# A change to a kernel

A Trainium2 kernel in raw Bass. Each change is traced through the code before it is run; then its result is given, and at the end why.

## The inputs

From the reference program:

~~~python
kernel_name = 'mk_xattn_ffn_d1_seqx_r4_8e2e26'
~~~

The reference program's inputs, by name, type and shape:

~~~text
x: float32 [4, 512, 256]
ctx_768: float32 [4, 512, 192]
L0_xattn_Wq: float32 [256, 256]
L0_xattn_bq: float32 [256]
L0_xattn_Wk: float32 [192, 256]
L0_xattn_bk: float32 [256]
L0_xattn_Wv: float32 [192, 256]
L0_xattn_bv: float32 [256]
L0_ffn_Wr: float32 [8, 256]
L0_ffn_W1: float32 [8, 1024, 256]
L0_ffn_b1: float32 [8, 1024]
L0_ffn_W2: float32 [8, 256, 1024]
L0_ffn_b2: float32 [8, 256]
~~~

## The kernel

This version passes the check below. Parts that the changes do not touch are left out, as marked.

~~~python
# ... lines 1 to 4 stand in the diff
F16 = mybir.dt.float16
BF16 = mybir.dt.bfloat16
I32 = mybir.dt.int32
ALU = mybir.AluOpType
ACT = mybir.ActivationFunctionType
AX = mybir.AxisListType
P = 128
B, LQ, D = 4, 512, 256
LK, TXT = 512, 192
E, M = 8, 1024
EPS = 1e-5
SCALE = float(D) ** -0.5
QT = LQ // P
KT = LK // P
NT = B * QT
DC = D // P
MC = M // P
TXT2 = TXT - P
N = NT * P
ROW = D + 4
# ... lines 25 to 27 left out
UNITS = 2 * E
RING = 3
EARLY = 9
EARLY_STEPS = 2 * LQ // TR
XR = 6
YR = 4
# ... lines 34 to 39 stand in the diff
STAGES = 6
LOW_ORDER = (1, 0, 3, 2, 4, 5, 7, 6, 8, 9, 11, 10, 13, 12, 15, 14)
HIGH_ON_SCALAR = (1, 3, 5, 7, 9, 11, 13, 12, 15, 14)
SCALE_AT = {(0, "begin"): 0, (0, "middle"): 1, (0, "end"): 2, (1, "middle"): 3, (1, "end"): 4,
            (2, "middle"): 5, (2, "end"): 6, (3, "begin"): 7}
WARMING = 60
VW = 2
def projection_order():
    def steps(name, b, count):
        return [(name, b, k) for k in range(count)]
    def sums(b, hook):
        return steps("sum", SCALE_AT[b, hook], 1) if (b, hook) in SCALE_AT else []
    order = steps("a", 0, 1) + steps("u", 0, 1) + steps("v", 0, VW) + steps("xt", 0, DC) + steps("q", 0, DC)
    for b in range(B):
        order += sums(b, "begin")
        if b:
            order += steps("x2t", b - 1, DC) + steps("logits", b - 1, 1)
        order += sums(b, "middle")
        if b + 1 < B:
            order += steps("xt", b + 1, DC)
            order += steps("v", b + 1, VW) + steps("q", b + 1, DC) + sums(b, "end")
# ... lines 61 to 67 left out
def build(nc, x, ctxT, WqT, bq, WkT, Wv, WrT, W1T, b1, W2T, b2, rows, out):
    uses = projection_order()
    with ExitStack() as ctx:
        def psum(name, shape, dt=F32):
            return ctx.enter_context(nc.psum_tensor(name, shape, dt))
        def sem(name):
            return ctx.enter_context(nc.semaphore(name))
        def sb(name, shape, dt=F32, scope=ctx):
            return scope.enter_context(nc.sbuf_tensor(name, shape, dt))
        w1h = sb("w1h", [P, E, DC * M], F16)
        w1l = sb("w1l", [P, E, DC * M], F16)
        w2h = sb("w2h", [P, E, MC * D], F16)
        w2l = sb("w2l", [P, E, MC * D], F16)
# ... lines 81 to 90 stand in the diff
        tile_no = sb("tile_no", [P, TILES])
# ... lines 92 to 99 stand in the diff
        undo = sb("undo", [P, E])
        warm = sb("warm", [P, 2])
        base = sb("base", [P, E])
        nextrow = sb("nextrow", [P, B + 1, E])
        expert_of = sb("expert_of", [P, TILES], I32)
        row_of = sb("row_of", [P, TILES], I32)
# ... lines 106 to 108 left out
        meta = sb("meta", [P, XR, ROW - D])
# ... lines 110 to 113 left out
        (wq_sb, wk_sb, wv_sb), (xs,) = again_as(
            [("wq_sb", [P, DC, D]), ("wk_sb", [P, DC, D]), ("wv_sb", [P, 2, D])],
            [("xs", [P, XR, 2, DC, TR], F16)])
        (staged,), (g, b2_sb, gh, gl) = again_as(
            [("staged", [P, RING, DC * M])],
            [("g", [P, 2, MC, TR]), ("b2_sb", [P, E, D]), ("gh", [P, 2, MC, TR], F16), ("gl", [P, 2, MC, TR], F16)])
        (probs,), (y2,) = again_as([("probs", [P, 2, LK])], [("y2", [P, YR, D])])
        (probsT,), (y1, again, gates, _) = again_as(
            [("probsT", [P, 2, KT, P])],
            [("y1", [P, 2, D]), ("again", [P, TILES]), ("gates", [P, YR, 3]), ("rest", [P, 2 * D - TILES - 3 * YR])])
        wr_sb = sb("wr_sb", [P, DC, E])
        bq_sb = sb("bq_sb", [P, DC])
        fold = sb("fold", [P, DC, D])
        fold_bias = sb("fold_bias", [P, 2])
        b1q = sb("b1q", [P, E, MC])
        x_sb = sb("x_sb", [P, 2, QT, D])
        ctx_sb = sb("ctx_sb", [P, 2, LK])
        xn = w2h[:, E - 1, :].bitcast(F32).rearrange("p (q d) -> p q d", q=QT)
        normT = sb("normT", [P, DC, LQ])
        qT = sb("qT", [P, DC, LQ])
        v_sb = sb("v_sb", [P, KT, D])
        xn2 = [xn, xn, xn, v_sb[:]]
        send = [sb(f"send{k}", [P, QT, ROW]) for k in range(2)]
        send_half = [a[:, :, 0:D].bitcast(F16).rearrange("p q (h d) -> p q h d", h=2) for a in send]
        stats = sb("stats", [P, 2, NT, 6])
        mv = sb("mv", [P, 2, NT, 2])
        vare = sb("vare", [P, 2, NT])
        rstd = sb("rstd", [P, 2, NT])
        negmax = sb("negmax", [P, NT])
# ... lines 143 to 156 stand in the diff
        early_space = wq_sb[:].rearrange("p c n -> p (c n)")
        late_space = ctx_sb[:].rearrange("p c n -> p (c n)")
        late_space_2 = qT[:].rearrange("p c n -> p (c n)")
        proj = [psum(f"proj{i}", [P, 512]) for i in range(2)]
# ... lines 161 to 168 left out
        wr_in = sem("wr_in")
# ... lines 170 to 179 left out
        proj_full = sem("proj_full")
        proj_free = [sem(f"proj_free{i}") for i in range(2)]
# ... lines 182 to 192 left out
        t_full = sem("t_full")
        pt_ready = sem("pt_ready")
# ... lines 195 to 204 stand in the diff
        scale_ready = sem("scale_ready")
        high_pool = sem("high_pool")
# ... lines 207 to 222 left out
        rows_low = sem("rows_low")
# ... lines 224 to 227 left out
        def bank_of(*use):
            return proj[uses[use] % 2]
# ... lines 230 to 245 left out
        def _(sp):
# ... lines 247 to 270 left out
            sp.dma_start(wr_sb[:], WrT.rearrange("(c p) n -> p c n", p=P)).then_inc(wr_in, 16)
# ... lines 272 to 290 left out
            def load_rows(t):
# ... lines 292 to 294 left out
                sp.dma_start_transpose(xs[:, t % XR].rearrange("p h c n -> p (h c) n"),
                                       rows_half[bass.ds(first, TR), 0:2 * D]).then_inc(xs_in[t % XR], 16)
                sp.dma_start(meta[:, t % XR, :], rows[bass.ds(first, TR), D:ROW]).then_inc(meta_in[t % XR], 16)
# ... lines 298 to 300 left out
            sp.wait_ge(proj_full, uses["q", B - 1, DC - 1] + 1)
# ... lines 302 to 306 left out
            for i in range(2):
                sp.wait_ge(sent[i], 16 * NT)
# ... lines 309 to 312 left out
        @block.gpsimd
        def _(pool):
# ... lines 315 to 321 stand in the diff
            nc.gpsimd.memset(fresh[:], 1.0)
            nc.gpsimd.memset(warm[:], 0.0)
            pool.wait_ge(prep, 3)
            nc.gpsimd.affine_select(out=ident[:], in_=ident[:], compare_op=ALU.not_equal, fill=1.0, base=0,
                                    pattern=[[-1, P]], channel_multiplier=1)
            nc.gpsimd.affine_select(out=before[:], in_=ones[:], compare_op=ALU.is_gt, fill=0.0, base=0,
# ... lines 328 to 334 stand in the diff
            nc.gpsimd.iota(lane[:], pattern=[[0, 1]], base=0, channel_multiplier=1, **exact)
            nc.gpsimd.iota(send[0][:, 0, D + 3:D + 4].bitcast(I32), pattern=[[0, 1]], base=N, channel_multiplier=1)
            nc.gpsimd.iota(base[:], pattern=[[REGION, E]], base=TR, channel_multiplier=0, **exact).then_inc(consts, 1)
            def rsqrt(which, b, var, done):
                pool.wait_ge(var, b + 1)
                nc.gpsimd.tensor_tensor(rstd[:, which, b * QT:(b + 1) * QT], vare[:, which, b * QT:(b + 1) * QT],
                                        half[:, b * QT:(b + 1) * QT], ALU.pow).then_inc(done, 1)
            def high(u):
# ... lines 343 to 355 stand in the diff
            pool.wait_ge(consts, 1)
            rsqrt(0, 0, ln_var, ln_rstd)
            for e in range(E):
                pool.dma_start(rows[e * REGION:e * REGION + TR, :], send[0][:, 0, :]).then_inc(zeros_set, 16)
            pool.dma_start(out[N:N + TR, :], send[0][:, 0, 0:D]).then_inc(spare_set, 16)
# ... lines 361 to 368 left out
            rsqrt(1, 1, ln2_var, ln2_rstd)
            split_low(1)
# ... lines 371 to 379 stand in the diff
            rsqrt(1, 3, ln2_var, ln2_rstd)
            pool.wait_ge(stored, 16 * (B - 2))
            pool.wait_ge(spare_set, 16)
            def scatter(t):
# ... lines 384 to 387 left out
                pool.indirect_dma_start(out=out, out_offset=bass.IndirectOffsetOnAxis(ap=meta[:, t % XR, 3:4].bitcast(I32), axis=0),
                                        in_=y2[:, t % YR, :], in_offset=None, compute_op=ALU.add).then_inc(added, 16)
            def mark(t):
# ... lines 391 to 397 left out
                nc.gpsimd.tensor_scalar(gates[:, v, 0:1], choice, rank, fresh[:, t:t + 1], ALU.is_equal,
                                        ALU.mult).then_inc(marked, 1)
                pool.wait_ge(marked, t * 3 + 1)
                nc.gpsimd.tensor_scalar(gates[:, v, 1:2], gates[:, v, 0:1], fresh[:, t:t + 1], second, ALU.subtract,
                                        ALU.mult).then_inc(marked, 1)
                pool.wait_ge(marked, t * 3 + 2)
                nc.gpsimd.tensor_scalar(gates[:, v, 2:3], gates[:, v, 0:1], first, gates[:, v, 1:2], ALU.mult,
                                        ALU.subtract).then_inc(marked, 1)
            mark(0)
            mark(1)
# ... lines 408 to 413 stand in the diff
                if t + 2 < TILES:
                    mark(t + 2)
                scatter(t)
                if 1 <= t < 3:
                    send_rows(B - 1, t - 1)
        @block.tensor
        def _(pe):
# ... lines 421 to 423 left out
            def begin(use):
                n = uses[use]
                if n >= 2:
                    pe.wait_ge(proj_free[n % 2], n // 2)
                return proj[n % 2]
            def taken(use):
                pe.wait_ge(proj_free[uses[use] % 2], uses[use] // 2 + 1)
            def fold_keys():
                pe.wait_ge(wqk_in, 32)
                bank = begin(("a", 0, 0))
                for c in range(DC):
                    for k in range(DC):
                        i = nc.tensor.matmul(bank[:, c * D:(c + 1) * D], wq_sb[:, k, c * P:(c + 1) * P], wk_sb[:, k, :],
                                             start=(k == 0), stop=(k == DC - 1))
                i.then_inc(proj_full, 1)
                pe.wait_ge(bq_in, 16)
                bank = begin(("u", 0, 0))
                for c in range(2):
                    for k in range(DC):
                        i = nc.tensor.matmul(bank[:, c:c + 1], wk_sb[:, k, c * P:(c + 1) * P], bq_sb[:, k:k + 1],
                                             start=(k == 0), stop=(k == DC - 1))
                i.then_inc(proj_full, 1)
            def values(b):
                pe.wait_ge(ctx_in, 32 * (b + 1))
                for v in range(VW):
                    bank = begin(("v", b, v))
# ... lines 450 to 454 left out
                    i.then_inc(proj_full, 1)
            def turn_rows(name, b, src):
                for c in range(DC):
                    bank = begin((name, b, c))
                    for q in range(QT):
                        i = nc.tensor.transpose(bank[:, q * P:(q + 1) * P], src[:, q, c * P:(c + 1) * P], ident[:])
                    i.then_inc(proj_full, 1)
# ... lines 462 to 464 left out
            def queries(b):
                taken(("xt", b, 0))
                taken(("xt", b, 1))
                for c in range(DC):
                    bank = begin(("q", b, c))
# ... lines 470 to 472 left out
                    i.then_inc(proj_full, 1)
# ... lines 474 to 492 left out
            def attend(b, q):
# ... lines 494 to 497 left out
                for k in range(KT):
                    i = nc.tensor.matmul(o_ps[n % 2][:, 0:D], probsT[:, n % 2, k, :], v_sb[:, k, :],
                                         start=(k == 0), stop=(k == KT - 1))
                i.then_inc(o_full, 1)
            def turn_normal(b):
                pe.wait_ge(xn2_ready, b + 1)
                turn_rows("x2t", b, xn2[b])
            def logits(b):
                bank = begin(("logits", b, 0))
                taken(("x2t", b, 0))
                taken(("x2t", b, 1))
                for q in range(QT):
                    for c in range(DC):
                        i = nc.tensor.matmul(bank[:, q * E:(q + 1) * E], normT[:, c, q * P:(q + 1) * P],
                                             wr_sb[:, c, :], start=(c == 0), stop=(c == DC - 1))
                i.then_inc(proj_full, 1)
            def ranks(b):
                bank = begin(("rank", b, 0))
                pe.wait_ge(chosen_ready, b + 1)
                m = chosen[:].rearrange("p q e -> p (q e)")
                n = QT * E
                nc.tensor.matmul(bank[:, 0:n], before[:], m, start=True, stop=False, skip_group_check=True)
                for k in range(1, QT):
                    nc.tensor.matmul(bank[:, k * E:n], ones[:], m[:, 0:n - k * E], start=False, stop=False,
                                     skip_group_check=True)
                for k in range(QT):
                    i = nc.tensor.matmul(bank[:, n:n + E], ones[:], m[:, k * E:(k + 1) * E], start=False,
                                         stop=(k == QT - 1), skip_group_check=True)
                i.then_inc(proj_full, 1)
            def add_all(b, hook):
                if (b, hook) not in SCALE_AT:
                    return
# ... lines 530 to 537 stand in the diff
            values(0)
            pe.wait_ge(consts, 1)
            turn_x(0)
# ... lines 541 to 547 stand in the diff
                scores(b, 0)
                scores(b, 1)
                add_all(b, "begin")
                if b:
# ... lines 552 to 557 stand in the diff
                attend(b, 0)
# ... lines 559 to 567 left out
                if not last:
                    values(b + 1)
                    queries(b + 1)
                    add_all(b, "end")
                    if b:
                        ranks(b - 1)
            pe.wait_ge(tables_ready, 1)
            def expert(t):
                return pe.value_load(expert_of[0:1, t:t + 1], min_val=0, max_val=E - 1)
            def first_weight(w, c, m, e):
                at = c * M + m * P
                return w[:, bass.ds(e, 1), at:at + P].rearrange("p a n -> p (a n)")
            def second_weight(w, m, e):
                return w[:, bass.ds(e, 1), m * D:(m + 1) * D].rearrange("p a n -> p (a n)")
# ... lines 582 to 599 left out
            def second(t, m, e):
                if m == 0:
                    if t < 2:
                        pe.wait_ge(x2_ready, NT - 1 + t)
# ... lines 604 to 607 left out
                for k, (l, w) in enumerate(((gh, w2h), (gh, w2l), (gl, w2h))):
                    i = nc.tensor.matmul(y_ps[t % 2][:, 0:D], l[:, t % 2, m, :], second_weight(w, m, e),
# ... lines 610 to 612 left out
            pe.wait_ge(low_ready, UNITS)
            e_of = {0: expert(0), 1: expert(1)}
            for step in range(TILES * MC + MC + LAG):
# ... lines 616 to 620 left out
                if first:
# ... lines 622 to 634 stand in the diff
                        pe.wait_ge(tables_ready, 2)
# ... lines 636 to 639 left out
        def _(act):
# ... lines 641 to 644 left out
            def take(use, out_ap, in_ap, bias=None, scale=1.0):
                n = uses[use]
                act.wait_ge(proj_full, n + 1)
                if bias is None:
                    nc.scalar.activation(out_ap, in_ap, ACT.Copy, scale=scale).then_inc(proj_free[n % 2], 1)
                else:
                    nc.scalar.activation(out_ap, in_ap, ACT.Identity, bias=bias, scale=scale).then_inc(proj_free[n % 2], 1)
            def soft(b, q):
# ... lines 653 to 656 left out
                nc.scalar.activation(probs[:, n % 2, :], s_ps[n % 2][:, 0:LK], ACT.Exp, bias=negmax[:, n:n + 1],
# ... lines 658 to 665 left out
            def square(u):
# ... lines 667 to 669 left out
                nc.scalar.activation(junk, stage(u), ACT.Square, accum_out=sq[:, u, 0:1]).then_inc(squared, 1)
            def high(u):
                act.wait_ge(scale_ready, u // 2 + 1)
                if u == 13:
                    act.wait_ge(squared, UNITS)
# ... lines 675 to 681 stand in the diff
                act.wait_ge(xn2_ready, b + 1)
                if b >= 2:
                    act.wait_ge(sent[b % 2], 32 * QT * (b // 2))
                if b == 0:
# ... lines 686 to 694 stand in the diff
                for v in range(VW):
                    take(("v", b, v), *value_tile(b, v))
            def queries(b):
                for c in range(DC):
                    take(("q", b, c), qT[:, c, :], bank_of("q", b, c)[:, 0:LQ], bias=fold_bias[:, c:c + 1])
# ... lines 700 to 702 left out
            def store(b):
# ... lines 704 to 706 left out
                act.dma_start(out[b * LQ:(b + 1) * LQ, :].rearrange("(t p) d -> p t d", p=P),
                              x_sb[:, b % 2, :, :]).then_inc(stored, 16)
            def take_logits(b):
                take(("logits", b, 0), lg[:].rearrange("p a b -> p (a b)"), bank_of("logits", b, 0)[:, 0:QT * E])
            def exp_table():
                nc.scalar.activation(warm[:, 1:2], warm[:, 0:1], ACT.Exp).then_inc(warmed, 1)
            act.wait_ge(consts, 1)
            exp_table()
            take(("a", 0, 0), fold[:].rearrange("p c n -> p (c n)"), bank_of("a", 0, 0)[:], scale=SCALE)
            take(("u", 0, 0), fold_bias[:], bank_of("u", 0, 0)[:, 0:2], scale=SCALE)
            act.wait_ge(proj_free[0], 1)
            act.wait_ge(proj_free[1], 1)
# ... lines 719 to 729 left out
            def logits_half(b):
                soft(b, 2)
# ... lines 732 to 739 stand in the diff
            square(2)
# ... lines 741 to 758 left out
            soft(1, 3)
# ... lines 760 to 765 stand in the diff
            take(("v", 2, 0), *value_tile(2, 0))
# ... lines 767 to 775 left out
            soft(2, 3)
# ... lines 777 to 782 stand in the diff
            take(("v", 3, 0), *value_tile(3, 0))
# ... lines 784 to 794 left out
            soft(3, 3)
# ... lines 796 to 801 stand in the diff
            gelu_table()
            act.wait_ge(warmed, 2)
            act.wait_ge(tables_ready, 1)
            def gelus(t, s, e):
                act.wait_ge(h_full, t * QUARTERS + (s + 1))
                for m in range(s * MQ, (s + 1) * MQ):
                    i = nc.scalar.activation(g[:, t % 2, m, :], h_ps[s][:, (m % MQ) * TR:(m % MQ + 1) * TR], ACT.Gelu,
                                             bias=b1_sb[:, bass.ds(e, 1), m:m + 1].rearrange("p a n -> p (a n)"),
                                             scale=down[:, bass.ds(e * 2, 1), 0:1].rearrange("p a n -> p (a n)").bitcast(F32))
                i.then_inc(g_ready, 1)
            def weigh(t):
# ... lines 813 to 816 left out
                nc.scalar.activation(y2[:, t % YR, :], y1[:, t % 2, :], ACT.Copy, scale=gates[:, t % YR, 2:3]).then_inc(y_ready, 1)
            for t in range(TILES):
# ... lines 819 to 821 left out
                for s in range(QUARTERS):
# ... lines 823 to 836 stand in the diff
            weigh(TILES - 1)
        @block.vector
        def _(dve):
            links = [0]
            def link(ins):
                links[0] += 1
                ins.then_inc(chain, 1)
                dve.wait_ge(chain, links[0])
            def set_out():
# ... lines 846 to 852 stand in the diff
            def aggregate(which, b, ready, done):
# ... lines 854 to 858 left out
                nc.vector.tensor_scalar(vare[:, which, tiles], mv[:, which, tiles, 1], EPS, None, ALU.add).then_inc(done, 1)
            def normal(which, b, q, dst):
                n = QT * b + q
                return nc.vector.tensor_scalar(dst, x_sb[:, b % 2, q, :], mv[:, which, n, 0:1], rstd[:, which, n:n + 1],
                                               ALU.subtract, ALU.mult)
# ... lines 864 to 868 left out
            def ln1_apply(b):
                dve.wait_ge(ln_rstd, b + 1)
                if b:
# ... lines 872 to 878 stand in the diff
            def ln2_apply(b):
                dve.wait_ge(ln2_rstd, b + 1)
                if b == B - 1:
                    dve.wait_ge(o_full, NT)
                else:
                    dve.wait_ge(proj_full, uses["xt", b + 1, DC - 1] + 1)
                for q in range(QT):
                    i = normal(1, b, q, xn2[b][:, q, :])
                i.then_inc(xn2_ready, 1)
            def row_max(b, q):
                n = QT * b + q
                dve.wait_ge(s_full, n + 1)
                nc.vector.tensor_reduce(negmax[:, n:n + 1], s_ps[n % 2][:, 0:LK], AX.X, ALU.max,
                                        negate=True).then_inc(max_ready, 1)
            def invert(b, q):
                n = QT * b + q
                dve.wait_ge(p_ready, n + 1)
                nc.vector.reciprocal(rowinv[:, n:n + 1], rowsum[:, n:n + 1]).then_inc(inv_ready, 1)
            def residual(b, q):
# ... lines 898 to 900 left out
                nc.vector.scalar_tensor_tensor(out=x_sb[:, b % 2, q, :], in0=o_ps[n % 2][:, 0:D], scalar=rowinv[:, n:n + 1],
                                               in1=x_sb[:, b % 2, q, :], op0=ALU.mult, op1=ALU.add).then_inc(x2_ready, 1)
                dve.wait_ge(x2_ready, n + 1)
                nc.vector.bn_stats(stats[:, 1, n, :], x_sb[:, b % 2, q, :]).then_inc(stats2_ready, 1)
            def scale(b, hook):
                if (b, hook) not in SCALE_AT:
                    return
                e = SCALE_AT[b, hook]
# ... lines 909 to 921 stand in the diff
                if e == E - 1:
                    by_unit = down[:].rearrange("p (e k) c -> p e k c", k=2).bitcast(F32)
                    nc.vector.tensor_tensor(undo[:], by_unit[:, :, 0, 1], by_unit[:, :, 1, 0], ALU.mult)
            def low(u):
# ... lines 926 to 929 left out
                if u >= UNITS - 4:
                    dve.wait_ge(low_ready, LOW_ORDER.index(u))
# ... lines 932 to 959 stand in the diff
                if b >= 2:
                    dve.wait_ge(sent[b % 2], 32 * QT * (b // 2))
# ... lines 962 to 973 stand in the diff
                dve.wait_ge(proj_full, n + 1)
                ahead = nextrow[:, b, :].unsqueeze(1).to_broadcast([P, QT, E])
                link(nc.vector.tensor_tensor(next_at[:], bank[:, 0:QT * E].rearrange("p (q e) -> p q e", e=E), ahead, ALU.add))
                nc.vector.tensor_tensor(nextrow[:, b + 1, :], bank[:, QT * E:QT * E + E], nextrow[:, b, :],
                                        ALU.add).then_inc(proj_free[n % 2], 1)
# ... lines 979 to 985 stand in the diff
                at = 4 * E
                below = early_space[:, at:at + E * EARLY_STEPS].rearrange("p (e t) -> p e t", t=EARLY_STEPS)
                at += E * EARLY_STEPS
                product = early_space[:, at:at + n * E].rearrange("p (t e) -> p t e", e=E)
                at += n * E
                ended, mine, first_tile, offset, region = (early_space[:, at + k * n:at + (k + 1) * n] for k in range(5))
                def per_tile(a):
                    return a.unsqueeze(2).to_broadcast([P, n, E])
                def per_expert(a):
                    return a.unsqueeze(1).to_broadcast([P, n, E])
                link(nc.vector.scalar_tensor_tensor(out=count, in0=nextrow[:, B - 2, :], scalar=1.0 - TR, in1=base[:],
                                                    op0=ALU.add, op1=ALU.subtract))
                link(nc.vector.tensor_tensor(below, count.unsqueeze(2).to_broadcast([P, E, EARLY_STEPS]),
                                             steps[:, 0:EARLY_STEPS].unsqueeze(1).to_broadcast([P, E, EARLY_STEPS]), ALU.is_gt))
                link(nc.vector.tensor_reduce(tiles, below, AX.X, ALU.add))
                link(nc.vector.tensor_tensor_scan(last, tiles, none[:], 0.0, ALU.add, ALU.add))
                link(nc.vector.tensor_tensor(first, last, tiles, ALU.subtract))
                nc.vector.tensor_scalar(first, first, float(n), None, ALU.min)
                link(nc.vector.tensor_scalar(last, last, float(n), None, ALU.min))
                link(nc.vector.tensor_tensor(taken_early[:], last, first, ALU.subtract))
                link(nc.vector.tensor_tensor(product, per_tile(tile_no[:, 0:n]), per_expert(last), ALU.is_ge))
                link(nc.vector.tensor_reduce(ended, product, AX.X, ALU.add))
                link(nc.vector.tensor_scalar(mine, ended, float(E - 1), None, ALU.min))
                nc.vector.tensor_copy(expert_of[:, 0:n], mine)
                nc.vector.tensor_scalar(rank_of[:, 0:n], mine, -1.0, float(E), ALU.mult, ALU.add)
                link(nc.vector.tensor_tensor(product, per_tile(mine), per_expert(expert_no[:]), ALU.is_equal))
                link(nc.vector.tensor_tensor(product, product, per_expert(first), ALU.mult))
                link(nc.vector.tensor_reduce(first_tile, product, AX.X, ALU.add))
                link(nc.vector.tensor_tensor(offset, tile_no[:, 0:n], first_tile, ALU.subtract))
                link(nc.vector.tensor_scalar(offset, offset, float(TR), None, ALU.mult))
                link(nc.vector.tensor_scalar(region, mine, float(REGION), float(TR), ALU.mult, ALU.add))
                nc.vector.tensor_tensor(row_of[:, 0:n], offset, region, ALU.add).then_inc(tables_ready, 1)
# ... lines 1018 to 1049 left out
            def late_tables_3():
                link(nc.vector.tensor_tensor(product, belongs, per_expert(shift), ALU.mult))
                link(nc.vector.tensor_reduce(first_tile, product, AX.X, ALU.add))
                link(nc.vector.tensor_scalar(less_tile, less_tile, float(TR), None, ALU.subtract))
                link(nc.vector.tensor_tensor(offset, tile_no[:, 0:n_late], first_tile, ALU.subtract))
                link(nc.vector.tensor_scalar(offset, offset, float(TR), None, ALU.mult))
                link(nc.vector.tensor_tensor(start, offset, less_tile, ALU.min))
                link(nc.vector.tensor_scalar(region, mine, float(REGION), float(TR), ALU.mult, ALU.add))
                nc.vector.tensor_tensor(row_of[:, late], start, region, ALU.add)
                link(nc.vector.tensor_tensor(again[:, late], offset, start, ALU.subtract))
# ... lines 1060 to 1069 left out
            scale(b, "begin")
# ... lines 1071 to 1079 left out
            scale(b, "middle")
# ... lines 1081 to 1083 left out
            residual(b, 2)
            residual(b, 3)
# ... lines 1086 to 1104 stand in the diff
                invert(b, 1)
# ... lines 1106 to 1113 stand in the diff
                residual(b, 3)
                aggregate(1, b, stats2_ready, ln2_var)
# ... lines 1116 to 1138 stand in the diff
            low(15)
            residual(b, 3)
# ... lines 1141 to 1144 left out
            def split(t, s, e):
# ... lines 1146 to 1149 left out
                nc.vector.tensor_scalar(gh[:, u, m, :], g[:, u, m, :], by, None, ALU.mult).then_inc(g_high, 1)
                dve.wait_ge(g_high, t * HALVES + (s + 1))
                nc.vector.scalar_tensor_tensor(out=gl[:, u, m, :], in0=g[:, u, m, :], scalar=by, in1=gh[:, u, m, :],
                                               op0=ALU.mult, op1=ALU.subtract).then_inc(gs_ready, 1)
            def result(t, e):
                u = t % 2
                dve.wait_ge(y_full, t + 1)
                nc.vector.scalar_tensor_tensor(out=y1[:, u, :], in0=y_ps[u][:, 0:D], scalar=undo[:, bass.ds(e, 1)],
                                               in1=b2_sb[:, bass.ds(e, 1), :].rearrange("p a n -> p (a n)"),
                                               op0=ALU.mult, op1=ALU.add).then_inc(y_biased, 1)
            def begin_late(t):
# ... lines 1161 to 1170 stand in the diff
                    dve.wait_ge(b2_in, 16)
                if t >= 1:
# ... lines 1173 to 1197 stand in the diff
           L0_ffn_Wr, L0_ffn_W1, L0_ffn_b1, L0_ffn_W2, L0_ffn_b2):
    import numpy as np
    from concourse import bacc
    from concourse.bass_utils import run_bass_kernel_spmd
# ... lines 1202 to 1204 left out
    def with_bias(w, b):
        zeros = np.zeros((2 * P - TXT - 1, D), np.float32)
        return np.concatenate([np.asarray(w), np.asarray(b).reshape(1, D), zeros])
# ... lines 1208 to 1222 left out
    out = nc.dram_tensor("out", (N + TR, D), F32, kind="ExternalOutput").ap()
# ... lines 1224 to 1226 left out
    return r.results[0]["out"][:N].reshape(B, LQ, D)
~~~

## The check

Each version is built for the chip and then run in the instruction-level simulator with its race detector on. The run must end, and the outputs must be finite and agree with the reference within bounds. A version can fail by a data race, a semaphore race, a deadlock, NaN or inf, wrong values, a read of memory that it has not written, or a refusal by the build. The simulator fills memory that was never written with NaN and refuses most reads of bytes that still belong to an earlier tile.

## Change 1, to the kernel above

~~~diff
--- before.py
+++ after.py
@@ -1,4 +1,5 @@
 from contextlib import ExitStack
+import math
 import concourse.bass as bass
 from concourse import mybir
 F32 = mybir.dt.float32
@@ -34,6 +35,7 @@
 QUARTERS = 4
 MQ = MC // QUARTERS
 LAG = 2
+LOWEST = -3.0e38
 HALVES = 2
 MH = MC // HALVES
 STAGE_OF = (0, 1, 2, 3, 4, 5, 0, 1, 2, 4, 3, 5, 1, 4, 0, 2)
@@ -81,10 +83,10 @@
         ident = sb("ident", [P, P])
         before = sb("before", [P, P], BF16)
         ones = sb("ones", [P, P], BF16)
-        ones32 = sb("ones32", [P, P])
+        twos = sb("twos", [P, P])
+        wide = sb("wide", [P, P])
         half = sb("half", [P, NT])
         rank8 = sb("rank8", [P, QT, E])
-        token = sb("token", [P, NT], I32)
         lane = sb("lane", [P, 1])
         b1_sb = sb("b1_sb", [P, E, MC])
         steps = sb("steps", [P, N // TR])
@@ -92,8 +94,6 @@
         expert_no = sb("expert_no", [P, E])
         none = sb("none", [P, E])
         sq = sb("sq", [P, UNITS, 2])
-        total = sb("total", [P, UNITS, 2])
-        bound = sb("bound", [P, UNITS, 2])
         power = sb("power", [P, UNITS, 2], I32)
         up = sb("up", [P, UNITS, 2], I32)
         down = sb("down", [P, UNITS, 2], I32)
@@ -143,14 +143,13 @@
         rowsum = sb("rowsum", [P, NT])
         rowinv = sb("rowinv", [P, NT])
         lg = sb("lg", [P, QT, E])
-        ez = sb("ez", [P, QT, E])
-        less_top, first_at, first_one, others, second_at, second_one, next_at = (
+        less_top, picked, first_one, others, second_one, next_at = (
             sb(name, [P, QT, E]) for name in
-            ("less_top", "first_at", "first_one", "others", "second_at", "second_one", "next_at"))
+            ("less_top", "picked", "first_one", "others", "second_one", "next_at"))
         place_of = sb("place_of", [P, 2, QT, E])
-        top, second_exp, first8, second8, exp_sum, exp_inv = (
+        top, second_less, second_exp, first8, second8, exp_sum, euler = (
             sb(name, [P, QT]) for name in
-            ("top", "second_exp", "first8", "second8", "exp_sum", "exp_inv"))
+            ("top", "second_less", "second_exp", "first8", "second8", "exp_sum", "euler"))
         place_sum = sb("place_sum", [P, 2, QT])
         chosen = sb("chosen", [P, QT, E], BF16)
         place = sb("place", [P, B, 2, QT], I32)
@@ -195,10 +194,11 @@
         inv_ready = sem("inv_ready")
         o_full = sem("o_full")
         x2_ready = sem("x2_ready")
-        lz_ready = sem("lz_ready")
-        ez_ready = sem("ez_ready")
+        second_ready = sem("second_ready")
+        exp_ready = sem("exp_ready")
         chosen_ready = sem("chosen_ready")
-        gate_ready = sem("gate_ready")
+        gates_set = sem("gates_set")
+        places_set = sem("places_set")
         sent = [sem(f"sent{i}") for i in range(2)]
         staged_in = [sem(f"staged_in{i}") for i in range(STAGES)]
         squared = sem("squared")
@@ -315,7 +315,8 @@
             nc.gpsimd.memset(ones[:], 1.0).then_inc(prep, 1)
             nc.gpsimd.memset(ident[:], 0.0).then_inc(prep, 1)
             nc.gpsimd.memset(send[0][:], 0.0).then_inc(prep, 1)
-            nc.gpsimd.memset(ones32[:], 1.0)
+            nc.gpsimd.memset(twos[:], 2.0)
+            nc.gpsimd.memset(wide[:], 4.0 * D)
             nc.gpsimd.memset(half[:], -0.5)
             nc.gpsimd.memset(none[:], 0.0)
             nc.gpsimd.memset(sq[:], 0.0)
@@ -328,7 +329,7 @@
                                     pattern=[[1, P]], channel_multiplier=-1)
             exact = dict(allow_small_or_imprecise_dtypes=True)
             nc.gpsimd.iota(rank8[:], pattern=[[0, QT], [-1, E]], base=E, channel_multiplier=0, **exact)
-            nc.gpsimd.iota(token[:], pattern=[[P, NT]], base=0, channel_multiplier=1)
+            nc.gpsimd.memset(euler[:], math.e)
             nc.gpsimd.iota(steps[:], pattern=[[TR, N // TR]], base=0, channel_multiplier=0, **exact)
             nc.gpsimd.iota(tile_no[:], pattern=[[1, TILES]], base=0, channel_multiplier=0, **exact)
             nc.gpsimd.iota(expert_no[:], pattern=[[1, E]], base=0, channel_multiplier=0, **exact)
@@ -343,13 +344,20 @@
                 pool.wait_ge(scale_ready, u // 2 + 1)
                 nc.gpsimd.tensor_scalar(unit_tiles(u)[0], stage(u), up[:, u, 0:1].bitcast(F32), None,
                                         ALU.mult).then_inc(high_pool, 1)
+            def second_exps(b):
+                pool.wait_ge(second_ready, b + 1)
+                pool.wait_ge(gates_set, b)
+                nc.gpsimd.tensor_tensor(second_exp[:], euler[:], second_less[:], ALU.pow).then_inc(exp_ready, 1)
             def split_low(b):
                 pool.wait_ge(rows_high, b + 1)
+                nc.gpsimd.iota(send[b % 2][:, :, D + 3:D + 4].bitcast(I32), pattern=[[P, QT], [0, 1]], base=b * LQ,
+                               channel_multiplier=1).then_inc(rows_low, 1)
                 half = send_half[b % 2]
                 nc.gpsimd.tensor_tensor(half[:, :, 1, :], xn2[b], half[:, :, 0, :], ALU.subtract).then_inc(rows_low, 1)
             def send_rows(b, k):
-                pool.wait_ge(gate_ready, b + 1)
-                pool.wait_ge(rows_low, b + 1)
+                pool.wait_ge(gates_set, b + 1)
+                pool.wait_ge(places_set, b + 1)
+                pool.wait_ge(rows_low, 2 * b + 2)
                 for q in range(QT):
                     pool.indirect_dma_start(out=rows, out_offset=bass.IndirectOffsetOnAxis(ap=place[:, b, k, q:q + 1], axis=0),
                                             in_=send[b % 2][:, q, :], in_offset=None).then_inc(sent[b % 2], 16)
@@ -371,9 +379,9 @@
             high(8)
             send_rows(0, 0)
             rsqrt(0, 3, ln_var, ln_rstd)
+            send_rows(0, 1)
             high(10)
             rsqrt(1, 2, ln2_var, ln2_rstd)
-            send_rows(0, 1)
             split_low(2)
             send_rows(1, 0)
             send_rows(1, 1)
@@ -408,6 +416,7 @@
             send_rows(B - 2, 0)
             send_rows(B - 2, 1)
             split_low(B - 1)
+            second_exps(B - 1)
             for t in range(TILES):
                 if t == EARLY:
                     pool.wait_ge(stored, 16 * B)
@@ -530,8 +539,11 @@
                 e = SCALE_AT[b, hook]
                 pe.wait_ge(squared, 2 * e + 2)
                 bank = begin(("sum", e, 0))
-                nc.tensor.matmul(bank[:, 0:4], ones32[:], sq[:, 2 * e:2 * e + 2, :].rearrange("p u k -> p (u k)"),
-                                 start=True, stop=True).then_inc(proj_full, 1)
+                nc.tensor.matmul(bank[:, 0:4], twos[:], sq[:, 2 * e:2 * e + 2, :].rearrange("p u k -> p (u k)"),
+                                 start=True, stop=False, skip_group_check=True)
+                bounds = bank[:, 0:4].rearrange("p (u k) -> p u k", k=2)
+                nc.tensor.matmul(bounds[:, :, 1], wide[:], sq[:, 2 * e:2 * e + 2, 0],
+                                 start=False, stop=True, skip_group_check=True).then_inc(proj_full, 1)
             fold_keys()
             pe.wait_ge(wv_in, 16)
             pe.wait_ge(pad_set, 2)
@@ -541,7 +553,6 @@
             pe.wait_ge(proj_free[0], 1)
             pe.wait_ge(proj_free[1], 1)
             queries(0)
-            pe.wait_ge(wr_in, 16)
             pe.wait_ge(b1q_ready, 1)
             for b in range(B):
                 last = b == B - 1
@@ -552,6 +563,8 @@
                     turn_normal(b - 1)
                 turn_probs(b, 0)
                 scores(b, 2)
+                if b == 1:
+                    pe.wait_ge(wr_in, 16)
                 if b:
                     logits(b - 1)
                 turn_probs(b, 1)
@@ -622,13 +635,13 @@
                     if m == 0:
                         pe.wait_ge(xs_in[t % XR], rows_landed(t))
                     hidden(t, m, e_of[t])
+                if (t, m) == (0, 4):
+                    ranks(B - 2)
+                if (t, m) == (0, 6):
+                    turn_normal(B - 1)
                 if (t, m) == (1, 2):
-                    ranks(B - 2)
-                if (t, m) == (1, 6):
-                    turn_normal(B - 1)
-                if (t, m) == (2, 2):
                     logits(B - 1)
-                if (t, m) == (4, 2):
+                if (t, m) == (2, 4):
                     ranks(B - 1)
                 if m == MC // 2 and t + 2 < TILES:
                     if t + 2 == EARLY:
@@ -675,7 +688,7 @@
                 if u in (12, 14):
                     act.wait_ge(low_ready, lows_to(10))
                 if u == UNITS - 1:
-                    act.wait_ge(rows_low, B - 1)
+                    act.wait_ge(rows_low, 2 * B - 2)
                 nc.scalar.activation(unit_tiles(u)[0], stage(u), ACT.Copy,
                                      scale=up[:, u, 0:1].bitcast(F32)).then_inc(high_scalar, 1)
             def rows_hi(b):
@@ -686,9 +699,11 @@
                     act.wait_ge(zeros_set, 16 * E)
                     act.wait_ge(spare_set, 16)
                 nc.scalar.activation(send_half[b % 2][:, :, 0, :], xn2[b], ACT.Copy).then_inc(rows_high, 1)
-            def exps(b):
-                act.wait_ge(lz_ready, b + 1)
-                nc.scalar.activation(ez[:], less_top[:], ACT.Exp).then_inc(ez_ready, 1)
+            def second_exps(b):
+                act.wait_ge(second_ready, b + 1)
+                if b:
+                    act.wait_ge(gates_set, b)
+                nc.scalar.activation(second_exp[:], second_less[:], ACT.Exp).then_inc(exp_ready, 1)
             def value_tile(b, v):
                 return v_sb[:, 2 * v:2 * v + 2, :].rearrange("p k d -> p (k d)"), bank_of("v", b, v)[:]
             def values(b):
@@ -732,8 +747,6 @@
                 if b:
                     take_logits(b - 1)
                 take_turned(b, 1)
-                if b:
-                    exps(b - 1)
             softmax_half(0)
             high(1)
             logits_half(0)
@@ -760,6 +773,7 @@
             take_turned(1, 2)
             square(8)
             take_turned(1, 3)
+            second_exps(0)
             high(7)
             turned_rows("xt", 2)
             square(9)
@@ -777,6 +791,7 @@
             take_turned(2, 2)
             square(12)
             take_turned(2, 3)
+            second_exps(1)
             high(11)
             turned_rows("xt", 3)
             square(13)
@@ -796,6 +811,7 @@
             take_turned(3, 2)
             high(14)
             take_turned(3, 3)
+            second_exps(2)
             def gelu_table():
                 nc.scalar.activation(warm[:, 1:2], warm[:, 0:1], ACT.Gelu).then_inc(warmed, 1)
             act.wait_ge(warmed, 1)
@@ -823,14 +839,12 @@
                     gelus(t, s, e)
                     if (t, s) == (0, 0):
                         store(B - 1)
-                    if (t, s) == (1, 0):
+                    if (t, s) == (0, 2):
                         rows_hi(B - 1)
-                    if (t, s) == (1, 2):
+                    if (t, s) == (0, 3):
                         turned_rows("x2t", B - 1)
-                    if (t, s) == (2, 0):
+                    if (t, s) == (1, 1):
                         take_logits(B - 1)
-                    if (t, s) == (2, 2):
-                        exps(B - 1)
                     if s == 1 and t >= 2:
                         weigh(t - 2)
             weigh(TILES - 2)
@@ -846,7 +860,7 @@
                 dve.wait_ge(b_in, 16)
                 dve.wait_ge(consts, 1)
                 link(nc.vector.tensor_tensor(b1q[:], b1_sb[:], b1_sb[:], ALU.mult))
-                link(nc.vector.tensor_scalar(b1q[:], b1q[:], 4.0, None, ALU.mult))
+                link(nc.vector.tensor_scalar(b1q[:], b1q[:], 2.0, None, ALU.mult))
                 nc.vector.tensor_reduce(sq[:].rearrange("p (e k) c -> p e k c", k=2)[:, :, 0, 1], b1q[:], AX.X,
                                         ALU.add).then_inc(b1q_ready, 1)
                 link(nc.vector.tensor_copy(nextrow[:, 0, :], base[:]))
@@ -872,7 +886,7 @@
                     dve.wait_ge(proj_full, uses["xt", b - 1, 1] + 1)
                 if b >= 2:
                     dve.wait_ge(proj_full, uses["x2t", b - 2, DC - 1] + 1)
-                    dve.wait_ge(rows_low, b - 1)
+                    dve.wait_ge(rows_low, 2 * b - 2)
                 for q in range(QT):
                     i = normal(0, b, q, xn[:, q, :])
                 i.then_inc(xn_ready, 1)
@@ -909,13 +923,10 @@
                 n = uses["sum", e, 0]
                 u = slice(2 * e, 2 * e + 2)
                 dve.wait_ge(proj_full, n + 1)
-                sums = proj[n % 2][:, 0:4].rearrange("p (u k) -> p u k", k=2)
-                nc.vector.tensor_copy(total[:, u, 1], sums[:, :, 1])
-                nc.vector.tensor_scalar(bound[:, u, 0], sums[:, :, 0], 2.0, 2.0 ** -100, ALU.mult, ALU.max)
-                nc.vector.tensor_scalar(bound[:, u, 1], sums[:, :, 0], 4.0 * D, None, ALU.mult).then_inc(proj_free[n % 2], 1)
+                bounds = proj[n % 2][:, 0:4].rearrange("p (u k) -> p u k", k=2)
+                nc.vector.tensor_scalar(power[:, u, :], bounds.bitcast(I32), 24, None,
+                                        ALU.logical_shift_right).then_inc(proj_free[n % 2], 1)
                 dve.wait_ge(proj_free[n % 2], n // 2 + 1)
-                link(nc.vector.tensor_tensor(bound[:, u, 1], bound[:, u, 1], total[:, u, 1], ALU.add))
-                link(nc.vector.tensor_scalar(power[:, u, :], bound[:, u, :].bitcast(I32), 24, None, ALU.logical_shift_right))
                 link(nc.vector.tensor_scalar(down[:, u, :], power[:, u, :], 2.0 ** 23, 49 * 2.0 ** 23, ALU.mult, ALU.add))
                 nc.vector.tensor_scalar(up[:, u, :], power[:, u, :], -2.0 ** 23, 205 * 2.0 ** 23, ALU.mult,
                                         ALU.add).then_inc(scale_ready, 1)
@@ -932,28 +943,30 @@
                 hi, lo = unit_tiles(u)
                 nc.vector.scalar_tensor_tensor(out=lo, in0=stage(u), scalar=up[:, u, 0:1].bitcast(F32),
                                                in1=hi, op0=ALU.mult, op1=ALU.subtract).then_inc(low_ready, 1)
-            def wide(a):
+            def spread(a):
                 return a.unsqueeze(2).to_broadcast([P, QT, E])
-            def route_logits(b):
+            def route_choice(b):
                 n = uses["logits", b, 0]
                 dve.wait_ge(proj_free[n % 2], n // 2 + 1)
+                if b:
+                    dve.wait_ge(gates_set, b)
+                    dve.wait_ge(places_set, b)
                 link(nc.vector.tensor_reduce(top[:], lg[:], AX.X, ALU.max))
-                nc.vector.tensor_tensor(less_top[:], lg[:], wide(top[:]), ALU.subtract).then_inc(lz_ready, 1)
-            def route_first(b):
-                dve.wait_ge(lz_ready, b + 1)
-                link(nc.vector.scalar_tensor_tensor(out=first_at[:], in0=less_top[:], scalar=0.0, in1=rank8[:],
+                link(nc.vector.tensor_tensor(less_top[:], lg[:], spread(top[:]), ALU.subtract))
+                link(nc.vector.scalar_tensor_tensor(out=picked[:], in0=less_top[:], scalar=0.0, in1=rank8[:],
                                                     op0=ALU.is_equal, op1=ALU.mult))
-                link(nc.vector.tensor_reduce(first8[:], first_at[:], AX.X, ALU.max))
-                link(nc.vector.tensor_tensor(first_one[:], rank8[:], wide(first8[:]), ALU.is_equal))
-            def route_second(b):
-                dve.wait_ge(ez_ready, b + 1)
-                link(nc.vector.scalar_tensor_tensor(out=others[:], in0=first_one[:], scalar=-2.0,
-                                                    in1=ez[:], op0=ALU.mult, op1=ALU.add))
-                link(nc.vector.tensor_reduce(second_exp[:], others[:], AX.X, ALU.max))
-                link(nc.vector.tensor_tensor(second_at[:], others[:], wide(second_exp[:]), ALU.is_equal))
-                link(nc.vector.tensor_tensor(second_at[:], second_at[:], rank8[:], ALU.mult))
-                link(nc.vector.tensor_reduce(second8[:], second_at[:], AX.X, ALU.max))
-                link(nc.vector.tensor_tensor(second_one[:], rank8[:], wide(second8[:]), ALU.is_equal))
+                link(nc.vector.tensor_reduce(first8[:], picked[:], AX.X, ALU.max))
+                link(nc.vector.tensor_tensor(first_one[:], rank8[:], spread(first8[:]), ALU.is_equal))
+                link(nc.vector.scalar_tensor_tensor(out=others[:], in0=first_one[:], scalar=LOWEST, in1=less_top[:],
+                                                    op0=ALU.mult, op1=ALU.add))
+                if b:
+                    dve.wait_ge(exp_ready, b)
+                nc.vector.tensor_reduce(second_less[:], others[:], AX.X, ALU.max).then_inc(second_ready, 1)
+                dve.wait_ge(second_ready, b + 1)
+                link(nc.vector.tensor_tensor(picked[:], others[:], spread(second_less[:]), ALU.is_equal))
+                link(nc.vector.tensor_tensor(picked[:], picked[:], rank8[:], ALU.mult))
+                link(nc.vector.tensor_reduce(second8[:], picked[:], AX.X, ALU.max))
+                link(nc.vector.tensor_tensor(second_one[:], rank8[:], spread(second8[:]), ALU.is_equal))
                 nc.vector.tensor_tensor(chosen[:], first_one[:], second_one[:], ALU.add).then_inc(chosen_ready, 1)
             def route_gates(b):
                 to = send[b % 2]
@@ -962,12 +975,11 @@
                 if b == 0:
                     dve.wait_ge(zeros_set, 16 * E)
                     dve.wait_ge(spare_set, 16)
+                dve.wait_ge(exp_ready, b + 1)
                 link(nc.vector.tensor_scalar(exp_sum[:], second_exp[:], 1.0, None, ALU.add))
-                link(nc.vector.reciprocal(exp_inv[:], exp_sum[:]))
-                nc.vector.tensor_copy(to[:, :, D], exp_inv[:])
-                nc.vector.tensor_tensor(to[:, :, D + 1], second_exp[:], exp_inv[:], ALU.mult)
-                nc.vector.tensor_copy(to[:, :, D + 2], first8[:])
-                nc.vector.tensor_copy(to[:, :, D + 3].bitcast(I32), token[:, QT * b:QT * (b + 1)])
+                link(nc.vector.reciprocal(to[:, :, D], exp_sum[:]))
+                nc.vector.tensor_tensor(to[:, :, D + 1], second_exp[:], to[:, :, D], ALU.mult)
+                nc.vector.tensor_copy(to[:, :, D + 2], first8[:]).then_inc(gates_set, 1)
             def route_places(b):
                 n = uses["rank", b, 0]
                 bank = proj[n % 2]
@@ -979,7 +991,7 @@
                 nc.vector.tensor_tensor(place_of[:, 0], next_at[:], first_one[:], ALU.mult)
                 link(nc.vector.tensor_tensor(place_of[:, 1], next_at[:], second_one[:], ALU.mult))
                 link(nc.vector.tensor_reduce(place_sum[:], place_of[:], AX.X, ALU.add))
-                nc.vector.tensor_copy(place[:, b, :, :], place_sum[:]).then_inc(gate_ready, 1)
+                nc.vector.tensor_copy(place[:, b, :, :], place_sum[:]).then_inc(places_set, 1)
             def early_tables():
                 n = EARLY
                 count, tiles, last, first = (early_space[:, k * E:(k + 1) * E] for k in range(4))
@@ -1086,19 +1098,16 @@
             aggregate(1, b, stats2_ready, ln2_var)
             low(3)
             ln2_apply(b)
+            scale(b, "end")
             low(2)
-            scale(b, "end")
             for b in range(1, B - 1):
                 u = 4 * b
                 row_max(b, 0)
                 row_max(b, 1)
-                if b >= 2:
-                    route_places(b - 2)
                 low(u)
                 row_max(b, 2)
                 invert(b, 0)
                 low(u + 1)
-                route_logits(b - 1)
                 ln1_moments(b + 1)
                 residual(b, 0)
                 row_max(b, 3)
@@ -1106,8 +1115,7 @@
                 ln1_apply(b + 1)
                 residual(b, 1)
                 scale(b, "middle")
-                route_first(b - 1)
-                route_second(b - 1)
+                route_choice(b - 1)
                 invert(b, 2)
                 invert(b, 3)
                 residual(b, 2)
@@ -1116,23 +1124,23 @@
                 low(u + 3)
                 ln2_apply(b)
                 route_gates(b - 1)
+                route_places(b - 1)
+                scale(b, "end")
                 low(u + 2)
-                scale(b, "end")
             b = B - 1
             row_max(b, 0)
             row_max(b, 1)
             scale(b, "begin")
-            route_places(b - 2)
+            early_tables()
             row_max(b, 2)
             invert(b, 0)
             low(13)
-            route_logits(b - 1)
             residual(b, 0)
             row_max(b, 3)
             invert(b, 1)
             low(12)
             residual(b, 1)
-            early_tables()
+            route_choice(b - 1)
             invert(b, 2)
             invert(b, 3)
             residual(b, 2)
@@ -1161,10 +1169,8 @@
                 if t == EARLY:
                     dve.wait_ge(tables_ready, 2)
             e_of = {0: expert(0)}
-            route_first(B - 2)
-            route_second(B - 2)
+            ln2_apply(B - 1)
             split(0, 0, e_of[0])
-            ln2_apply(B - 1)
             for t in range(TILES):
                 split(t, 1, e_of[t])
                 if t == 1:
@@ -1173,25 +1179,21 @@
                     result(t - 1, e_of[t - 1])
                 if t == 0:
                     route_gates(B - 2)
+                    route_places(B - 2)
                 if t + 1 < TILES:
                     begin_late(t + 1)
                     e_of[t + 1] = expert(t + 1)
                     split(t + 1, 0, e_of[t + 1])
                 if t == 0:
-                    route_places(B - 2)
+                    route_choice(B - 1)
                 if t == 1:
-                    route_logits(B - 1)
+                    route_gates(B - 1)
                 if t == 2:
-                    route_first(B - 1)
-                    route_second(B - 1)
-                if t == 3:
-                    route_gates(B - 1)
-                if t == 4:
                     route_places(B - 1)
                     late_tables_1()
-                if t == 5:
+                if t == 3:
                     late_tables_2()
-                if t == 6:
+                if t == 4:
                     late_tables_3()
             result(TILES - 1, e_of[TILES - 1])
 def kernel(x, ctx_768, L0_xattn_Wq, L0_xattn_bq, L0_xattn_Wk, L0_xattn_bk, L0_xattn_Wv, L0_xattn_bv,
~~~

### Trace

1. Hunks in order.
- `import math`, `LOWEST`.
- `ones32` becomes `twos`, `wide`; `token`, `total`, `bound`, `ez`, `exp_inv` go; `picked`, `second_less`, `euler` come.
- Semaphores: `second_ready`, `exp_ready`, `gates_set`, `places_set` replace three.
- GpSimd: new memsets; `second_exps(3)`; `split_low` gains an iota into column D+3 of `send[b % 2]`, two `rows_low` increments; `send_rows` waits; `send_rows(0, 1)` earlier.
- TensorE: `add_all` issues two matmuls; `wr_in` wait moves; `ranks(2)`, `turn_normal(3)`, `logits(3)`, `ranks(3)` earlier.
- ScalarE: `rows_low` count; `second_exps(0..2)`; batch-3 steps earlier.
- VectorE: `b1q` factor 2; `scale` shifts from PSUM; `route_choice`, `route_gates`, `route_places`; new order.

2. `rows_low` counts. `split_low(b)` ends at 2b+2. `send_rows` asks 2b+2. `high(15)` asks 2B-2=6 (three splits, formerly 3). `ln1_apply(b)` asks 2b-2: b=2 gives 2, b=3 gives 4. Each wait sits on a whole pair. Could an odd increment of the next split meet it? The next split waits for `rows_high` b+2, which lies behind `xn2_ready`, so an even value is reached only by both increments of earlier splits. Consistent.

3. The iota into `send[b % 2]`. It follows `pool.wait_ge(rows_high, b + 1)`; `rows_hi(b)` waited `sent[b % 2], 32 * QT * (b // 2)` for b≥2 and `zeros_set`, `spare_set` for b=0, so earlier DMA reads of that buffer have completed. Value: base b·LQ + 128q + partition equals the old `token` value 128(4b+q)+p. Apart from the opening memset and iota, the other writers touch columns D..D+2 and 0:D. The opening iota into `send[0][:, 0, D+3]` lies behind `consts`. Closed by `rows_high`.

4. `add_all` arithmetic. First matmul: columns 0:4 get 2·Σsq, `start=True`. Second adds 4D·Σsq[u,0] onto columns 1 and 3, whose written-bits the first set; the Trainium skill, "PSUM — Partial Sum Buffer", states that a matmul without the first flag accumulates where the bit is set. Column k=0 is 2·Σ (old `bound[...,0]`, less the 2^-100 floor); column k=1 is 2·Σ(2b²)+4D·Σ, equal to the old value with factor 4. The floor matters only for a weight block whose 2·Σ is below 2^-100. Operands are fp32, moving [128,2] with step 2, output with step 2. `twos` and `wide` are written before `consts`, which TensorE waits for ahead of the loop. The inner function `wide` is renamed `spread`, so no name clash remains.

5. `scale`. One VectorE read of PSUM as I32, output `power` I32 in SBUF; one PSUM input, 4-byte dtype. `proj_free` still gets one increment per use, and the following wait orders `power` before `down`. With `link` gone from two lines, `links` counts itself. Whether the builder takes a shift from PSUM, the Trainium skill does not say beyond allowing VectorE reads of any dtype.

6. Routing values. `others = first_one·(-3e38) + less_top` is finite: less_top is small. The max is second logit minus top; its exp equals the old max of `others`. On GpSimd, `euler ** second_less` gives about the same in fp32; `pow` with two SBUF tensors is the `rsqrt` form. `euler` is set before `consts`, and `pool.wait_ge(consts, 1)` follows. `picked` is reused through links; `to[:, :, D]` is read after a link.

7. Reuse hazards. `route_choice(b)` waits `gates_set`, `places_set` ≥ b, guarding `first8`, `first_one`, `second_one`; `exp_ready` ≥ b guards `second_less`. `second_exps(b)` waits `gates_set` ≥ b before overwriting `second_exp`; the copy that increments it is the last of `route_gates`, behind the multiply on the same engine. `chosen` is rewritten after `places_set` b, which lies behind `ranks(b-1)`. `exp_ready`: ScalarE gives 1, 2, 3; GpSimd gives 4 only after `gates_set` ≥ 3, which needs `exp_ready` 3. One order only. `lg`: `take_logits(b+1)` must follow the reads in `route_choice(b)`; ScalarE passes `second_exps(b)` (waiting `second_ready`) first, for b=0,1,2, and the reads of `lg` are linked before that. Closed by `second_ready`.

8. Attention-loop cycles. ScalarE `second_exps(0)` stands after `take_turned(1, 3)` and needs `route_choice(0)`, which VectorE runs before `invert(1, 2)` and which needs only `take_logits(0)`, earlier on ScalarE. VectorE then needs `exp_ready` 1 in `route_gates(0)`: ScalarE has passed it. `route_places(b-1)` now precedes `scale(b, "end")` and waits for `ranks(b-1)`, which TensorE issues after `add_all(b, "end")`. Does `ranks` need the bank that `scale` frees? "sum" is use n and "rank" follows it in TensorE's order, use n+1, the other bank; `begin` waits for use n-1, the last "q", freed by ScalarE's `queries`. Lines 61 to 67 are left out; TensorE's printed order gives n+1. ScalarE before `queries(2)`: `high(7)` needs `scale_ready` 4 (`scale(1, "middle")`), `square(9)` precedes the sum anyway. For b=2, `high(11)` needs 6, given at (2, "middle"). Next, sum at (3, "begin") reuses the bank of sum (2, "end"), freed by `scale(2, "end")` before `row_max(3, 0)`. No cycle.

9. `proj_free` per bank: rank n+1 freed before sum n; different semaphores. `proj_full` only rises, raised by one engine, so the lower `dve.wait_ge(proj_full, n + 1)` of the sum is already met. Fine.

10. `early_tables` earlier. It reads `nextrow[:, 2, :]`, written in `route_places(1)` with links and waits since then. It writes `early_space` (`wq_sb`), last read in `fold_keys`, behind many `proj_full` waits. In the old order it ran after `route_places(1)` too. Rows of batches 0 and 1 only are counted.

11. Expert phase. VectorE: `ln2_apply(3)`, `split(0,0)`, `split(0,1)`, gates(2), places(2), `split(1,0)`, choice(3). TensorE (0,4) `ranks(2)` needs `chosen_ready` 3, given in the batch-3 attention. (0,6) `turn_normal(3)` needs `xn2_ready` 4, first on VectorE; its banks need "logits" 2 freed and "rank" 2 freed. The latter is `route_places(2)`, after `split(0, 1)`, which needs gelus of quarter 3 of tile 0, hence `hidden(0, 7)`. Is that a cycle? If uses run logits(2)=k, rank(2)=k+1, x2t(3,0)=k+2, x2t(3,1)=k+3, then `begin(("x2t", 3, 1))` waits for `proj_free` of use k+1, released by `route_places(2)`.

12. Following that. TensorE's batch-3 pass (`last`) issues sum, x2t(2,0..1), logits(2), and no projection use afterwards in the printed lines; (3, "middle") is not in `SCALE_AT`. Then `ranks(2)`, then `turn_normal(3)`: consecutive uses, so x2t(3,1) shares the bank of rank(2) and must wait for `.then_inc(proj_free[n % 2], 1)` in `route_places(2)`. That call sits at `t == 0` after `split(0, 1, ...)`. `split(0, 1)` reads `g[:, 0, 4:8]`, written by `gelus(0, 2)` and `gelus(0, 3)`; the latter waits `h_full` ≥ 4, the quarter m=6,7. TensorE runs `hidden(0, 6)`, then blocks in `turn_normal(3)` at (0,6), before `hidden(0, 7)`. `h_full` 4 never comes. In the passing order the block stood at (1,6), with `route_places(2)` after `split(1, 0)`, needing only m≤3 of tile 1. The waits of `split` (1146 to 1149), of `hidden`, and the tail of the use order are left out; the data flow forces them. One escape: should step number and m be offset for `hidden`, the printed `hidden(t, m, ...)` uses the same m, so none.

13. Remaining: `wr_in` still precedes `logits(0)` at b=1. `rows_hi(3)` at (0,2) needs `sent[1]` 128, from batch 1, issued earlier. SBUF grows about 0.5 KiB for `wide`, offset partly by removed tiles; the total cannot be formed.

14. Weighing. The data hazards close by quoted waits. The cycle TensorE x2t(3,1) → `route_places(2)` → `split(0, 1)` → `gelus(0, 3)` → `hidden(0, 7)` → TensorE holds on every schedule, provided the unprinted use order matches issue order. A space or operand refusal is possible but unsupported. The expected result is a deadlock at the start of the expert phase.

Verdict before the run: it deadlocks (chance of passing: 12 in 100).

### Result

The version deadlocked.

~~~text
DeadlockException: Deadlock detected!
simulate(): machine quiescent with 15 timeline(s) still parked — deadlock:
  Core 0: ACT waits for PE, PE waits for ACT.
  Core 0: ACT is stuck at I-18421 (FusedRegOps, just before kernel.py:824): h_full (Sem169) is 3 and must be >= 4. PE I-2490 (Matmult, kernel.py:608) would add 1, but comes 11 instructions after I-2465, where PE is stuck; 152 more instructions would add to it.
  Core 0: PE is stuck at I-2465 (Matmult, kernel.py:469): proj_free1 (Sem116) is 22 and must be >= 23. ACT I-12374 (Activation, kernel.py:662) would add 1, but comes 5 instructions after I-18421, where ACT is stuck; 2 more instructions would add to it.
  Core 0: DVE is stuck at I-16000 (TensorScalarPtr, kernel.py:1158): g_ready (Sem170) is 3 and must be >= 4. ACT I-12370 (Activation, kernel.py:824) would add 1, but comes 3 instructions after I-18421, where ACT is stuck; 152 mor
~~~

## Trying a fix

Step 12 found it: PE's proj_free1 22 of 23 is x2t(3,1) awaiting `route_places(2)`; DVE's g_ready 3 of 4 and ACT's h_full 3 of 4 are its `split(0, 1)` and `gelus(0, 3)`. The message is cut. Moving `turn_normal(B - 1)` behind `hidden(0, 7)` must supply h_full 4.

~~~diff
--- before.py
+++ after.py
@@ -638,5 +638,5 @@
                 if (t, m) == (0, 4):
                     ranks(B - 2)
-                if (t, m) == (0, 6):
+                if (t, m) == (0, 7):
                     turn_normal(B - 1)
                 if (t, m) == (1, 2):
~~~

`hidden(0, 7)` now raises h_full to 4 before TensorE can block. ScalarE, `split(0, 1)`, `route_gates(2)` and `route_places(2)` then run in turn and free the bank. Issue order of the projection uses stays the same, and `turned_rows("x2t", B - 1)` still follows `gelus(0, 3)`. `logits(3)` and `ranks(3)` show no new cycle. No tile or count changes. The risk left is a race or value fault in the later phase that the deadlock hid. Chance of passing: 80 in 100.

The patched version passed the check.

The run confirms that the cycle is gone and that no race or wrong value showed behind it; the patched version was not run on a chip. The patch cures the fault: `hidden(0, 7)` is issued before `turn_normal(B - 1)` can wait. It gives up one `m` step of the earlier placement. By the printed order, calling `route_places(B - 2)` before `split(0, 1, ...)` would also break the cycle. That the waiting use is `x2t(3,1)` rests on the left-out end of the use order.

## Why change 1 failed

The rule comes from `begin`: use n waits `pe.wait_ge(proj_free[n % 2], n // 2)`, so the reader of use n-2 must have released the bank. Before the change that release needed only expert work that TensorE had already issued. The ScalarE instruction that the message offers is likely the release of use n itself, which cannot come first. A chip would hang too (not run): the Trainium skill, "Debugging Trainium Hangs", lists unsatisfiable semaphore waits as a cause of hangs.

The trace in hindsight. Steps 11 and 12 decided the case, and they hold. Step 12 rested on left-out lines (the waits of `split` and `hidden`, the tail of the use order) and kept the use number symbolic; the three stuck waits in the message fit it, with 47 as the use number. Step 8 also leaned on the unprinted use order; the same count agrees with it but does not fix where each `rank` stands.

The doubts of steps 5 and 13 (shift read from PSUM, SBUF space) are settled for the builder, since the version built and ran. Step 13 is wrong that the removed tiles offset `wide` only partly: by the printed shapes they free 576 bytes in each partition, and `wide` and the one further [P, QT] tile take 528. That played no part in the failure.

To carry over. When a call that takes one of two alternating PSUM banks moves earlier on TensorE, number the uses, find the instruction that frees use n-2, and check that neither it nor anything ahead of it in its engine's queue needs, directly or through another engine, TensorE work that comes after the wait for that bank.
